# A change to a kernel

A Trainium2 kernel in raw Bass. Each change is traced through the code before it is run; then its result is given, and at the end why.

## The kernel

This version passes the check below.

~~~python
from contextlib import ExitStack
import concourse.bass as bass
from concourse import mybir
F32 = mybir.dt.float32
ALU = mybir.AluOpType
ACT = mybir.ActivationFunctionType
AX = mybir.AxisListType
P = 128
LN_EPS = 1e-5
L2_EPS = 1e-12
def build(nc, x, adj, w_u, diag_u, par_u, w_i, diag_i, par_i, gamma, beta, l2_w, l2_b, l3_w, l3_b, out):
    N, F = x.shape
    BLK = 512
    NB = N // BLK
    TB = BLK // P
    NT = N // P
    UB = diag_u.shape[0] // BLK
    UT = UB * TB
    SWEEPS = 6
    HEAD = (0,) + (SWEEPS - 1) * (2,)
    SLOW_ENDS = (1, 2)
    QUICK_ENDS = (3, 4)
    REACH = 12
    HOLD, HELD = (3, 5), 3
    HT = TB // 2
    RING, NAT, NAT_FAR = 12, 6, 2
    SLOTS = 16
    BLOCKS = NB * NB
    COLUMN = NB // 2
    assert NB % 2 == 0 and RING >= NB + 2 and RING + NAT - NAT_FAR == SLOTS
    at_dram = nc.dram_tensor("a_transposed", [NB, NB, P, TB * BLK], F32, kind="Internal").ap()
    a_blocks = adj.rearrange("(t p) j -> p t j", p=P)
    x_rows = x.rearrange("(t p) f -> p t f", p=P)
    out_rows = out.rearrange("(t p) f -> p t f", p=P)
    ctx = ExitStack()
    with ctx:
        def sb(name, shape, dt=F32):
            return ctx.enter_context(nc.sbuf_tensor(name, shape, dt))
        def pb(name):
            return ctx.enter_context(nc.psum_tensor(name, [P, BLK], F32))
        def sem(name):
            return ctx.enter_context(nc.semaphore(name))
        blk = sb("blk", [P, SLOTS, TB, BLK])
        rows = sb("rows", [P, NT, F])
        part = sb("part", [P, N])
        row_part = sb("row_part", [P, NT, NB])
        inv_deg = sb("inv_deg", [P, NT])
        u_rows = sb("u_rows", [P, TB, F])
        u_turned = sb("u_turned", [P, BLK])
        x_turned = u_turned[0:F, :]
        ta, tb_, tc, centred = (sb(f"temp{k}", [P, TB, F]) for k in range(4))
        stats = sb("stats", [P, TB, nc.vector.BN_STATS_DIM])
        mean_var = sb("mean_var", [P, TB, nc.vector.BN_AGGR_DIM])
        row_sum = sb("row_sum", [P, TB])
        power_in = sb("power_in", [P, TB])
        power_out = sb("power_out", [P, TB])
        ident = sb("ident", [P, P])
        ident2 = sb("ident2", [P, F])
        w0 = sb("w0", [F, 2, F])
        w2x = sb("w2x", [F, 2, F])
        w3x = sb("w3x", [F, 2, F])
        twice = sb("twice", [P, 4, F])
        diag_flat = sb("diag_flat", [NT, P])
        diag = sb("diag", [P, NT])
        par = sb("par", [P, 2, 2])
        par_prod = sb("par_prod", [P, 2])
        vec = sb("vec", [P, 4, F])
        minus_half = sb("minus_half", [P, TB])
        with nc.sbuf_tensor("nat_far", [P, NAT_FAR, TB, BLK], F32) as nat_far, \
                nc.sbuf_tensor("e", [P, NT, F], F32) as e_rows:
            pass
        vectors = sb("vectors", [P, NT, 2, F])
        base = sb("base", [P, NT, F])
        ps_t = [pb(f"ps_turn{k}") for k in range(TB)]
        ps_u = [pb(f"ps_u{k}") for k in range(2)]
        ps_h = [pb(f"ps_h{k}") for k in range(2)]
        back = [ps[:, 0:TB * F].rearrange("p (t f) -> p t f", t=TB) for ps in ps_u]
        ps_both = ps_u
        ps_own = [ps_h, [ps_u[0], ps_t[2]]]
        yw = [[ps_t[n][:, k * TB * F:(k + 1) * TB * F].rearrange("p (t f) -> p t f", t=TB) for k in range(2)]
              for n in range(2)]
        ps_xt = ps_t[3]
        xw = ps_t[2][:, :].rearrange("p (t f) -> p t f", t=TB)
        ps_xt_in = ps_h[0]
        xw_in = ps_h[1][:, 0:TB * F].rearrange("p (t f) -> p t f", t=TB)
        consts_loaded = sem("consts_loaded")
        weights_loaded = sem("weights_loaded")
        x_first_loaded = sem("x_first_loaded")
        x_loaded = sem("x_loaded")
        ident_ready = sem("ident_ready")
        diag_turned = sem("diag_turned")
        xt_ready = sem("xt_ready")
        xt_copied = sem("xt_copied")
        xw_ready = sem("xw_ready")
        xw_used = sem("xw_used")
        nat_loaded = [sem(f"nat_loaded{k}") for k in range(NAT)]
        nat_summed = sem("nat_summed")
        u_added = sem("u_added")
        u_copied = sem("u_copied")
        u_back = sem("u_back")
        u_ready = sem("u_ready")
        turned = sem("turned")
        at_evacuated = sem("at_evacuated")
        at_stored = [sem(f"at_stored{k}") for k in range(RING)]
        multiplied = sem("multiplied")
        h_added = sem("h_added")
        last_h_done = sem("last_h_done")
        hy_ready = sem("hy_ready")
        raw_loaded = [sem(f"raw_loaded{k}") for k in range(SLOTS)]
        block_done = sem("block_done")
        own_copied = sem("own_copied")
        kept = sem("kept")
        y_added = sem("y_added")
        y_back = sem("y_back")
        y_used = sem("y_used")
        var_ready = sem("var_ready")
        pow_ready = sem("pow_ready")
        rows_ready = sem("rows_ready")
        out_ready = sem("out_ready")
        stored = sem("stored")
        block = ctx.enter_context(nc.Block())
        N_CONSTS, N_WEIGHTS = 6, 16
        N_ROOTS = 6 * NB
        BASES = (1, 2)
        def at(s, r):
            return NB - 1 - r if s % 2 == 0 else r
        BOTH, END, BEGIN = range(3)
        blocks = []
        after, mid, ahead = {}, {}, {}
        def then(what, s, r, where=None):
            after.setdefault(len(blocks), []).append((what, s, r))
            if where is not None:
                where.setdefault(len(blocks), []).append((what, s, r))
        for s in range(SWEEPS):
            head = HEAD[s]
            if s == SWEEPS - 1:
                for r in range(head + 1, NB):
                    blocks += [(s, r, q, END) for q in range(r)]
                    then("turn", s, r, mid)
                break
            if s == 0:
                for r in range(NB - 1):
                    blocks += [(s, r, q, BEGIN) for q in range(r + 1)]
                    then("keep", s, r)
                blocks += [(s, NB - 1, q, BEGIN) for q in range(NB - 1)]
            else:
                for c in range(head + 1):
                    for r in range(c, head + 1):
                        blocks += [(s, r, c, BEGIN)]
                        if r == c:
                            then("keep", s, r)
                    if c > 0:
                        blocks += [(s, head + 1, c - 1, BOTH)]
                blocks += [(s, head + 1, head, BOTH)]
                then("turn", s, head + 1, mid)
                for r in range(head + 2, NB - 1):
                    blocks += [(s, r, q, BOTH) for q in range(r - 1)] + [(s, r - 1, r - 1, BEGIN)]
                    then("keep", s, r - 1)
                    blocks += [(s, r, r - 1, BOTH)]
                    then("turn", s, r, mid)
                r = NB - 1
                blocks += [(s, r, q, BOTH) for q in range(r - 1)]
                for q in (r - 1, r) if s in SLOW_ENDS else (r, r - 1):
                    if q == r:
                        blocks += [(s, r - 1, r - 1, BEGIN)]
                        then("keep", s, r - 1)
                    else:
                        blocks += [(s, r, q, BOTH)]
                        then("turn", s, r, mid)
            after_head = HEAD[s + 1]
            blocks += [(s + 1, r, q, END) for r in range(after_head, 1, -1) for q in range(1, r)]
            blocks += [(s, NB - 1, NB - 1, BEGIN)]
            then("keep", s, NB - 1)
            then("turn", s + 1, 0, mid)
            blocks += [(s + 1, r, 0, END) for r in range(after_head, 0, -1)]
            for r in range(1, after_head + 1):
                then("turn", s + 1, r, ahead if s + 1 < SWEEPS - 1 else mid)
        turn_at = {(s, r): b for b, events in after.items() for what, s, r in events if what == "turn"}
        for s in BASES:
            for r in range(NB):
                if r < 4:
                    b = turn_at[s, 4] + 1 + r
                elif r < NB - 2:
                    b = turn_at[s, r + 1] + 3
                elif r == NB - 2:
                    b = turn_at[s, NB - 1]
                else:
                    b = turn_at[s + 1, 0] - 1
                mid.setdefault(b, []).append(("turn_x", s, r))
                mid.setdefault(b + 1, []).insert(0, ("times_x", s, r))
                after.setdefault(b, []).append(("copy_x", s, r))
                events = after.setdefault(b + 1, [])
                if ("turn", s + 1, 0) in events:
                    events.insert(events.index(("turn", s + 1, 0)), ("base", s, r))
                else:
                    events.append(("base", s, r))
        group = [("own" if which == BEGIN else "both", s, r) for s, r, q, which in blocks]
        def opens(b):
            return group[b] not in group[:b]
        def closes(b):
            return group[b] not in group[b + 1:]
        in_both = [(s, r) for s in range(1, SWEEPS - 1) for r in range(HEAD[s] + 1, NB)]
        def n_kept(s, r):
            return sum(k <= (s, r) for k in in_both)
        def nat_slot(n):
            return RING + n % NAT if n % NAT < NAT - NAT_FAR else None
        def nat(n):
            return nat_far[:, n % NAT - (NAT - NAT_FAR)] if nat_slot(n) is None else blk[:, nat_slot(n)]
        left_turned = {n % RING: n for n in range(BLOCKS - RING, BLOCKS)}
        left_nat = {nat_slot(n): n for n in range(BLOCKS - NAT, BLOCKS) if nat_slot(n) is not None}
        spans, span_of = [[(i, NB - 1), []] for i in range(NB)], []
        for b, (s, r, q, which) in enumerate(blocks):
            key = at(s, r), at(s, q)
            found = [n for n in range(len(spans)) if spans[n][0] == key
                     and (n < NB and not spans[n][1]
                          or spans[n][1] and (b - spans[n][1][-1] <= REACH or s in HOLD and q < r <= HELD))]
            if found:
                spans[found[-1]][1].append(b)
                span_of.append(found[-1])
            else:
                span_of.append(len(spans))
                spans.append([key, [b]])
        slot_of = [(BLOCKS - NB + i) % RING for i in range(NB)]
        last_use = [0] * SLOTS
        for slot in range(SLOTS):
            if slot in left_nat:
                last_use[slot] = left_nat[slot] - 2 * BLOCKS
            elif left_turned[slot] < BLOCKS - NB:
                last_use[slot] = left_turned[slot] - BLOCKS
            else:
                last_use[slot] = spans[left_turned[slot] % NB][1][-1]
        loads = []
        load_no = [0] * NB
        for key, its in spans[NB:]:
            slot = min(range(SLOTS), key=lambda n: last_use[n])
            assert last_use[slot] < its[0]
            slot_of.append(slot)
            loads.append((key, slot, last_use[slot]))
            load_no.append(sum(1 for l in loads if l[1] == slot))
            last_use[slot] = its[-1]
        def raw(slot):
            return blk[:, slot]
        def half(k):
            return slice(k % 2 * F, (k % 2 + 1) * F)
        def y_parts(s, r):
            return slice(0, P) if s == SWEEPS - 1 or r <= HEAD[s] else half(s - 1)
        @block.sync
        def _(sp):
            sp.dma_start(rows[:, 0:TB, :], x_rows[:, 0:TB, :]).then_inc(x_first_loaded, 16)
            for dst, src in ((par[:, 0, :], par_u.partition_broadcast(P)),
                             (par[:, 1, :], par_i.partition_broadcast(P)), (w0[:, 1, :], w_i)):
                sp.dma_start(dst, src).then_inc(consts_loaded, 16)
            for n in range(BLOCKS):
                j, i = divmod(n, NB)
                if n >= NAT:
                    sp.wait_ge(turned, TB * (n - NAT + 1))
                    sp.wait_ge(u_added, n - NAT + 1)
                    sp.wait_ge(nat_summed, n - NAT + 1)
                sp.dma_start(nat(n), a_blocks[:, i * TB:(i + 1) * TB, j * BLK:(j + 1) * BLK])\
                    .then_inc(nat_loaded[n % NAT], 16)
                if n == 0:
                    sp.dma_start(rows[:, TB:NT, :], x_rows[:, TB:NT, :]).then_inc(x_loaded, 16)
            n_there = [0] * RING
            def wait_stored(n):
                if n_there[n % RING] < n // RING + 1:
                    n_there[n % RING] = n // RING + 1
                    sp.wait_ge(at_stored[n % RING], 16 * n_there[n % RING])
            for (i, j), slot, b in loads:
                wait_stored(NB * j + i)
                if slot < RING:
                    wait_stored(left_turned[slot])
                if b >= 0:
                    sp.wait_ge(block_done, b + 1)
                elif slot < RING:
                    sp.wait_ge(multiplied, left_turned[slot] + 1)
                else:
                    sp.wait_ge(turned, TB * (left_nat[slot] + 1))
                    sp.wait_ge(u_added, left_nat[slot] + 1)
                    sp.wait_ge(nat_summed, left_nat[slot] + 1)
                sp.dma_start(raw(slot).rearrange("p t n -> p (t n)"), at_dram[i, j])\
                    .then_inc(raw_loaded[slot], 16)
            for r in range(NB):
                sp.wait_ge(out_ready, r + 1)
                i = at(SWEEPS - 1, r)
                sp.dma_start(out_rows[:, i * TB:(i + 1) * TB, :], rows[:, i * TB:(i + 1) * TB, :])\
                    .then_inc(stored, 16)
            sp.wait_ge(stored, 16 * NB)
        @block.gpsimd
        def _(pool):
            nc.gpsimd.memset(ident[:, :], 0.0).then_inc(ident_ready, 1)
            pool.wait_ge(ident_ready, 1)
            nc.gpsimd.affine_select(out=ident[:, :], in_=ident[:, :], compare_op=ALU.not_equal, fill=1.0,
                                    base=0, pattern=[[-1, P]], channel_multiplier=1).then_inc(ident_ready, 1)
            with pool.Fori(0, N_ROOTS) as n:
                pool.wait_ge(var_ready, n + 1)
                nc.gpsimd.tensor_tensor(power_out[:, :], power_in[:, :], minus_half[:, :], ALU.pow)\
                    .then_inc(pow_ready, 1)
        @block.scalar
        def _(act):
            def const(dst, src, loaded=consts_loaded):
                act.dma_start(dst, src).then_inc(loaded, 16)
            const(diag_flat[0:UT, :], diag_u.rearrange("(t p) -> t p", p=P))
            const(diag_flat[UT:NT, :], diag_i.rearrange("(t p) -> t p", p=P))
            const(w0[:, 0, :], w_u)
            act.wait_ge(nat_loaded[0], 16)
            for k, v in enumerate((gamma, beta, l2_b, l3_b)):
                const(vec[:, k, :], v.partition_broadcast(P), weights_loaded)
            const(w2x[:, 0, :], l2_w[0:F, :], weights_loaded)
            const(w2x[:, 1, :], l2_w[F:2 * F, :], weights_loaded)
            const(w3x[:, 0, :], l3_w[0], weights_loaded)
            const(w3x[:, 1, :], l3_w[2], weights_loaded)
            for h in range(2):
                half = slice(h * F, (h + 1) * F)
                const(twice[half, 0, :], l2_w[F:2 * F, :], weights_loaded)
                for k in range(1, 4):
                    const(twice[half, k, :], l3_w[k], weights_loaded)
            def store(n):
                j, i = divmod(n, NB)
                act.wait_ge(at_evacuated, TB * (n + 1))
                act.dma_start(at_dram[i, j], blk[:, n % RING].rearrange("p t n -> p (t n)"))\
                    .then_inc(at_stored[n % RING], 16)
            for n in range(BLOCKS):
                if n >= RING:
                    act.wait_ge(multiplied, n - RING + 1)
                    act.wait_ge(at_stored[n % RING], 16 * (n // RING))
                for t in range(TB):
                    act.wait_ge(turned, TB * n + t + 1)
                    nc.scalar.activation(blk[:, n % RING, t, :], ps_t[t][:, :], ACT.Copy)\
                        .then_inc(at_evacuated, 1)
                    if t == 0 and n % 2 == 1:
                        store(n - 1)
                if n % 2 == 1:
                    store(n)
            def keep_own(b, s, r):
                act.wait_ge(block_done, b)
                act.wait_ge(y_back, NB * s + r + 1)
                i = at(s, r)
                nc.scalar.activation(part[:, i * BLK:(i + 1) * BLK], ps_own[s == 0][r % 2][:, :],
                                     ACT.Copy).then_inc(own_copied, 1)
            for b in sorted(after):
                for what, s, r in after[b]:
                    if what == "keep":
                        keep_own(b, s, r)
                    if what == "copy_x":
                        if (s, r) > (BASES[0], 0):
                            act.wait_ge(xw_ready, NB * s + r)
                        act.wait_ge(xt_ready, NB * s + r + 1)
                        nc.scalar.activation(x_turned, ps_xt[0:F, :], ACT.Copy).then_inc(xt_copied, 1)
        @block.tensor
        def _(pe):
            pe.wait_ge(ident_ready, 2)
            pe.wait_ge(consts_loaded, 16 * N_CONSTS)
            pe.matmul(ps_u[1][:, 0:NT], diag_flat[:, :], ident[0:NT, 0:NT], start=True, stop=True)\
                .then_inc(diag_turned, 1)
            pe.wait_ge(x_first_loaded, 16)
            def turn_x_in(i):
                if i > 0:
                    pe.wait_ge(xt_copied, i)
                    pe.wait_ge(x_loaded, 16)
                for t in range(TB):
                    mm = pe.transpose(ps_xt_in[0:F, t * P:(t + 1) * P], rows[:, i * TB + t, :], ident[:, :])
                mm.then_inc(xt_ready, 1)
            def times_w(i):
                pe.wait_ge(xt_copied, i + 1)
                if i > 0:
                    pe.wait_ge(xw_used, i)
                for t in range(TB):
                    mm = pe.matmul(xw_in[:, t, :], x_turned[:, t * P:(t + 1) * P], w0[:, int(i >= UB), :],
                                   start=True, stop=True)
                mm.then_inc(xw_ready, 1)
            def turn_block(n):
                pe.wait_ge(nat_loaded[n % NAT], 16 * (n // NAT + 1))
                for t in range(TB):
                    if n > 0:
                        pe.wait_ge(at_evacuated, TB * (n - 1) + t + 1)
                    for c in range(TB):
                        mm = pe.transpose(ps_t[t][:, c * P:(c + 1) * P], nat(n)[:, c, t * P:(t + 1) * P],
                                          ident[:, :])
                    mm.then_inc(turned, 1)
            def u_part(n):
                j, i = divmod(n, NB)
                pe.wait_ge(nat_loaded[n % NAT], 16 * (n // NAT + 1))
                if j == 0:
                    pe.wait_ge(xw_used, i + 1)
                elif j > 1 and i == 0:
                    pe.wait_ge(u_ready, j - 1)
                for c in range(TB):
                    mm = pe.matmul(ps_u[j % 2][half(c), :], e_rows[:, i * TB + c, :], nat(n)[:, c, :],
                                   start=i == 0 and c < 2, stop=i == NB - 1 and c >= TB - 2)
                mm.then_inc(u_added, 1)
            def u_turn_back(j):
                pe.wait_ge(u_copied, j + 1)
                for t in range(TB):
                    mm = pe.matmul(back[j % 2][:, t, :], u_turned[:, t * P:(t + 1) * P], ident2[:, :],
                                   start=True, stop=True)
                mm.then_inc(u_back, 1)
            def h_part(n):
                pe.wait_ge(u_ready, n // NB + 1)
                pe.wait_ge(at_evacuated, TB * (n + 1))
                if n > 1:
                    pe.wait_ge(h_added, n - 1)
                for t in range(TB):
                    mm = pe.matmul(ps_h[n % 2][half(t), :], u_rows[:, t, :], blk[:, n % RING, t, :],
                                   start=t < 2, stop=t >= TB - 2)
                mm.then_inc(multiplied, 1)
            for i in range(2):
                turn_x_in(i)
                times_w(i)
            for p in range(COLUMN):
                turn_block(2 * p)
                for i in (2 * p + 2, 2 * p + 3):
                    if i < NB:
                        turn_x_in(i)
                    if i % 2 == 0:
                        turn_block(2 * p + 1)
                    if i < NB:
                        times_w(i)
                u_part(2 * p)
                u_part(2 * p + 1)
            for p in range(COLUMN, BLOCKS // 2):
                u_part(2 * p)
                u_part(2 * p + 1)
                if p % COLUMN == 0:
                    u_turn_back(p // COLUMN - 1)
                turn_block(2 * p)
                turn_block(2 * p + 1)
                h_part(2 * p - NB)
                h_part(2 * p + 1 - NB)
            u_turn_back(NB - 1)
            pe.wait_ge(u_ready, NB)
            as_it_is = ident2[:, :]
            TURN = (None, (as_it_is,), (twice[:, 0, :],), (as_it_is, twice[:, 1, :]),
                    (as_it_is, twice[:, 2, :]), (twice[:, 3, :],))
            def turn(s, r):
                i, n = at(s, r), NB * s + r
                if r > 0:
                    pe.wait_ge(y_added, (NB - 1) * (s - 1) + r)
                else:
                    pe.wait_ge(own_copied, NB * s)
                    if n_kept(s - 1, NB - 1) > 0:
                        pe.wait_ge(kept, n_kept(s - 1, NB - 1))
                pe.wait_ge(y_used, n - 1)
                for k, weights in enumerate(TURN[s]):
                    for t in range(TB):
                        mm = pe.matmul(yw[n % 2][k][:, t, :], part[:, i * BLK + t * P:i * BLK + (t + 1) * P],
                                       weights, start=True, stop=True)
                mm.then_inc(y_back, 1)
            def turn_x(s, r):
                pe.wait_ge(rows_ready, NB * s + r + 1)
                if (s, r) > (BASES[0], 0):
                    pe.wait_ge(xt_copied, NB * s + r)
                for t in range(TB):
                    mm = pe.transpose(ps_xt[0:F, t * P:(t + 1) * P], vectors[:, at(s, r) * TB + t, s % 2, :],
                                      ident[:, :])
                mm.then_inc(xt_ready, 1)
            def times_x(s, r):
                pe.wait_ge(xt_copied, NB * s + r + 1)
                if (s, r) > (BASES[0], 0):
                    pe.wait_ge(xw_used, NB * s + r)
                else:
                    pe.wait_ge(own_copied, NB)
                weights = w2x[:, :, :].rearrange("p k f -> p (k f)") if s == 1 else w3x[:, 0, :]
                for t in range(TB):
                    mm = pe.matmul(xw[:, t, 0:(2 if s == 1 else 1) * F], x_turned[:, t * P:(t + 1) * P],
                                   weights, start=True, stop=True)
                mm.then_inc(xw_ready, 1)
            DO = {"turn": turn, "turn_x": turn_x, "times_x": times_x}
            def multiply_block(b):
                for what, s, r in ahead.get(b, ()):
                    DO[what](s, r)
                s, r, q, which = blocks[b]
                if load_no[span_of[b]] > 0:
                    pe.wait_ge(raw_loaded[slot_of[span_of[b]]], 16 * load_no[span_of[b]])
                if which != BEGIN:
                    pe.wait_ge(rows_ready, NB * s - q)
                if which != END:
                    pe.wait_ge(rows_ready, NB * s + q + 1)
                start, stop = opens(b), closes(b)
                if start and group[b][0] == "own":
                    if NB * s + r > 1:
                        pe.wait_ge(own_copied, NB * s + r - 1)
                elif start:
                    ps, pr = (s, r - 2) if r > 2 else (s - 1, NB - (2 if r == 2 else 1))
                    if ps > 0:
                        pe.wait_ge(y_added, (NB - 1) * (ps - 1) + pr)
                        if n_kept(ps, pr) > 0:
                            pe.wait_ge(kept, n_kept(ps, pr))
                    elif r == 2:
                        pe.wait_ge(own_copied, NB - 1)
                bank = ps_own[s == 0][r % 2] if which == BEGIN else ps_both[r % 2]
                tiles = raw(slot_of[span_of[b]])
                for t in range(TB):
                    if t == HT:
                        for what, s_then, r_then in mid.get(b, ()):
                            DO[what](s_then, r_then)
                    vs = vectors[:, at(s, q) * TB + t]
                    first, last = start and t == 0, stop and t == TB - 1
                    if which == BOTH:
                        left, acc = vs.rearrange("p h f -> p (h f)"), bank[:, :]
                    else:
                        k = s - 1 if which == END else s
                        left = vs[:, k % 2, :]
                        acc = bank[half(t), :]
                        first, last = start and t < 2, stop and t >= TB - 2
                    mm = pe.matmul(acc, left, tiles[:, t, :], start=first, stop=last)
                mm.then_inc(block_done, 1)
            def last_h_part(e):
                if e < 2:
                    pe.wait_ge(h_added, BLOCKS - NB + e - 1)
                else:
                    pe.wait_ge(hy_ready, e - 1)
                for t in range(TB):
                    mm = pe.matmul(ps_h[e % 2][half(t), :], u_rows[:, t, :],
                                   blk[:, (BLOCKS - 1 - e) % RING, t, :],
                                   start=t < 2, stop=t >= TB - 2)
                mm.then_inc(last_h_done, 1)
            row_0 = [[b for b in range(len(blocks)) if blocks[b][0] == 0 and blocks[b][1] == r]
                     for r in range(NB - 2)]
            pe.wait_ge(at_evacuated, TB * BLOCKS)
            last_h_part(0)
            for e in range(NB):
                i = NB - 1 - e
                pe.wait_ge(hy_ready, e + 1)
                if e > 1:
                    pe.wait_ge(y_used, e - 1)
                for t in range(TB):
                    mm = pe.matmul(yw[e % 2][0][:, t, :], part[:, i * BLK + t * P:i * BLK + (t + 1) * P], ident2[:, :],
                                   start=True, stop=True)
                mm.then_inc(y_back, 1)
                for k in range(1 if e == 0 else e + 2, min(e + 3, NB)):
                    last_h_part(k)
                for b in row_0[e - 1] if 1 <= e <= NB - 2 else ():
                    multiply_block(b)
            for b in range(len(row_0) * (len(row_0) + 1) // 2, len(blocks)):
                multiply_block(b)
            for what, s, r in mid.get(len(blocks), ()):
                DO[what](s, r)
        @block.vector
        def _(dve):
            V = nc.vector
            V.memset(minus_half[:, :], -0.5)
            dve.wait_ge(ident_ready, 2)
            dve.wait_ge(consts_loaded, 16 * N_CONSTS)
            V.tensor_tensor(ident2[:, :], ident[:, 0:F], ident[:, F:P], ALU.add)
            V.tensor_tensor(par_prod[:, :], par[:, :, 0], par[:, :, 1], ALU.mult)
            dve.drain()
            dve.wait_ge(diag_turned, 1)
            V.tensor_scalar(diag[:, 0:UT], ps_u[1][:, 0:UT], par_prod[:, 0:1], None, ALU.mult)
            V.tensor_scalar(diag[:, UT:NT], ps_u[1][:, UT:NT], par_prod[:, 1:2], None, ALU.mult)
            dve.drain()
            def make_e(i):
                tiles = slice(i * TB, (i + 1) * TB)
                dve.wait_ge(xt_ready, i + 1)
                V.tensor_copy(x_turned, ps_xt_in[0:F, :]).then_inc(xt_copied, 1)
                dve.wait_ge(xw_ready, i + 1)
                V.tensor_tensor(ta[:, :, :], xw_in,
                                diag[:, tiles].unsqueeze(2).broadcast_to([P, TB, F]), ALU.mult)
                dve.drain()
                V.tensor_tensor(e_rows[:, tiles, :], rows[:, tiles, :], ta[:, :, :], ALU.add).then_inc(xw_used, 1)
                dve.drain()
            def add_h(n):
                cols = slice(n % NB * BLK, (n % NB + 1) * BLK)
                dve.wait_ge(multiplied, n + 1)
                if n < NB:
                    V.tensor_copy(part[:, cols], ps_h[n % 2][:, :]).then_inc(h_added, 1)
                else:
                    V.tensor_tensor(part[:, cols], part[:, cols], ps_h[n % 2][:, :], ALU.add)\
                        .then_inc(h_added, 1)
            def copy_u(j):
                dve.wait_ge(u_added, NB * (j + 1))
                V.tensor_copy(u_turned[:, :], ps_u[j % 2][:, :]).then_inc(u_copied, 1)
            def copy_u_rows(j):
                dve.wait_ge(u_back, j + 1)
                V.tensor_copy(u_rows[:, :, :], back[j % 2]).then_inc(u_ready, 1)
            def sum_rows(n):
                j, i = divmod(n, NB)
                dve.wait_ge(nat_loaded[n % NAT], 16 * (n // NAT + 1))
                V.reduce_sum(row_part[:, i * TB:(i + 1) * TB, j], nat(n), AX.X).then_inc(nat_summed, 1)
            make_e(0)
            make_e(1)
            for p in range(COLUMN):
                for n in (2 * p, 2 * p + 1):
                    if n + 2 < NB:
                        make_e(n + 2)
                    sum_rows(n)
            copy_u(0)
            for p in range(COLUMN, BLOCKS // 2):
                sum_rows(2 * p)
                sum_rows(2 * p + 1)
                if p % COLUMN == 0:
                    copy_u_rows(p // COLUMN - 1)
                if p % COLUMN == COLUMN - 1:
                    copy_u(p // COLUMN)
                add_h(2 * p - NB)
                add_h(2 * p + 1 - NB)
            copy_u_rows(NB - 1)
            roots = [0]
            def ask_power():
                dve.drain().then_inc(var_ready, 1)
                roots[0] += 1
                return roots[0]
            def over_rows(v):
                return v.unsqueeze(2).broadcast_to([P, TB, F])
            def vec_rows(k):
                return vec[:, k, :].unsqueeze(1).broadcast_to([P, TB, F])
            def rows_of(t, i):
                return t[:, i * TB:(i + 1) * TB]
            def vectors_of(k, i):
                return rows_of(vectors, i)[:, :, k % 2, :]
            def centre(src):
                for t in range(TB):
                    V.bn_stats(stats[:, t, :], src[:, t, :])
                dve.drain()
                for t in range(TB):
                    V.bn_aggr(mean_var[:, t, :], stats[:, t, :])
                dve.drain()
                V.tensor_scalar(power_in[:, :], mean_var[:, :, 1], LN_EPS, None, ALU.add)
                root = ask_power()
                V.tensor_tensor(centred[:, :, :], src[:, :, :], over_rows(mean_var[:, :, 0]), ALU.subtract)
                return root
            def norm(src, dst, meanwhile=None):
                root = centre(src)
                dve.drain()
                if meanwhile is not None:
                    meanwhile()
                dve.wait_ge(pow_ready, root)
                V.tensor_tensor(dst, centred[:, :, :], over_rows(power_out[:, :]), ALU.mult)
                dve.drain()
            def end_l0(i, n, meanwhile=None, soon=None):
                x_i = rows_of(rows, i)
                dve.wait_ge(y_back, n + 1)
                root = centre(yw[n % 2][0])
                dve.drain().then_inc(y_used, 1)
                V.tensor_tensor(tb_[:, :, :], centred[:, :, :], vec_rows(0), ALU.mult)
                V.scalar_tensor_tensor(out=x_i, in0=x_i, scalar=2.0, in1=vec_rows(1), op0=ALU.mult, op1=ALU.add)
                dve.drain()
                dve.wait_ge(pow_ready, root)
                V.tensor_tensor(ta[:, :, :], tb_[:, :, :], over_rows(power_out[:, :]), ALU.mult)
                dve.drain()
                V.tensor_tensor(tb_[:, :, :], ta[:, :, :], x_i, ALU.add)
                dve.drain()
                norm(tb_, vectors_of(0, i), meanwhile)
                dve.drain().then_inc(rows_ready, 1)
            def end_l1(i, n, meanwhile=None, soon=None):
                x_i = vectors_of(0, i)
                V.tensor_scalar(tb_[:, :, :], x_i, 0.9, 1.0, ALU.mult, ALU.add)
                dve.wait_ge(y_back, n + 1)
                V.tensor_tensor(ta[:, :, :], yw[n % 2][0], x_i, ALU.mult)
                dve.drain().then_inc(y_used, 1)
                V.reduce_sum(row_sum[:, :], ta[:, :, :], AX.X)
                dve.drain()
                V.tensor_scalar(row_sum[:, :], row_sum[:, :], 0.01, None, ALU.mult)
                dve.drain()
                V.tensor_tensor(ta[:, :, :], tb_[:, :, :], over_rows(row_sum[:, :]), ALU.subtract)
                dve.drain()
                if soon is not None:
                    soon()
                norm(ta, vectors_of(1, i), meanwhile)
                dve.drain().then_inc(rows_ready, 1)
            def base_l2(i, n):
                dve.wait_ge(xw_ready, n + 1)
                V.tensor_tensor(ta[:, :, :], xw[:, :, F:2 * F], over_rows(rows_of(inv_deg, i)), ALU.mult)
                V.tensor_tensor(tb_[:, :, :], xw[:, :, 0:F], vec_rows(2), ALU.add)
                dve.drain().then_inc(xw_used, 1)
                V.tensor_tensor(rows_of(base, i), ta[:, :, :], tb_[:, :, :], ALU.add)
                dve.drain()
            def end_l2(i, n, meanwhile=None, soon=None):
                x_i = vectors_of(1, i)
                dve.wait_ge(y_back, n + 1)
                V.tensor_tensor(ta[:, :, :], yw[n % 2][0], over_rows(rows_of(inv_deg, i)), ALU.mult)
                dve.drain().then_inc(y_used, 1)
                V.tensor_tensor(tb_[:, :, :], ta[:, :, :], rows_of(base, i), ALU.add)
                dve.drain()
                V.scalar_tensor_tensor(out=ta[:, :, :], in0=tb_[:, :, :], scalar=0.0, in1=tb_[:, :, :],
                                       op0=ALU.max, op1=ALU.mult)
                V.tensor_scalar(tc[:, :, :], tb_[:, :, :], 0.0, None, ALU.max)
                dve.drain()
                if soon is not None:
                    soon()
                V.reduce_sum(row_sum[:, :], ta[:, :, :], AX.X)
                dve.drain()
                V.tensor_scalar(power_in[:, :], row_sum[:, :], L2_EPS * L2_EPS, None, ALU.max)
                root = ask_power()
                if meanwhile is not None:
                    meanwhile()
                dve.wait_ge(pow_ready, root)
                V.tensor_tensor(ta[:, :, :], tc[:, :, :], over_rows(power_out[:, :]), ALU.mult)
                dve.drain()
                V.tensor_tensor(tb_[:, :, :], ta[:, :, :], x_i, ALU.add)
                dve.drain()
                norm(tb_, vectors_of(2, i))
                dve.drain().then_inc(rows_ready, 1)
            def base_l3(i, n):
                dve.wait_ge(xw_ready, n + 1)
                V.tensor_tensor(ta[:, :, :], xw[:, :, 0:F], vec_rows(3), ALU.add)
                dve.drain().then_inc(xw_used, 1)
                V.tensor_tensor(rows_of(base, i), ta[:, :, :], vectors_of(2, i), ALU.add)
                dve.drain()
            def end_t1(i, n, meanwhile=None, soon=None):
                dve.wait_ge(y_back, n + 1)
                V.tensor_copy(vectors_of(3, i), yw[n % 2][0]).then_inc(rows_ready, 1)
                V.tensor_tensor(rows_of(base, i), yw[n % 2][1], rows_of(base, i), ALU.add)
                dve.drain().then_inc(y_used, 1)
            def end_t2(i, n, meanwhile=None, soon=None):
                total = rows_of(base, i)
                dve.wait_ge(y_back, n + 1)
                V.scalar_tensor_tensor(out=vectors_of(4, i), in0=yw[n % 2][0], scalar=2.0, in1=vectors_of(2, i),
                                       op0=ALU.mult, op1=ALU.subtract).then_inc(rows_ready, 1)
                V.scalar_tensor_tensor(out=total, in0=yw[n % 2][1], scalar=2.0, in1=total,
                                       op0=ALU.mult, op1=ALU.add)
                dve.drain().then_inc(y_used, 1)
            def end_l3(i, n, meanwhile=None, soon=None):
                dve.wait_ge(y_back, n + 1)
                V.scalar_tensor_tensor(out=ta[:, :, :], in0=yw[n % 2][0], scalar=2.0, in1=rows_of(base, i),
                                       op0=ALU.mult, op1=ALU.add)
                dve.drain().then_inc(y_used, 1)
                norm(ta, rows_of(rows, i), meanwhile)
                dve.drain().then_inc(out_ready, 1)
            ENDS = (None, end_l1, end_l2, end_t1, end_t2, end_l3)
            def add_last_h(e):
                cols = slice((NB - 1 - e) * BLK, (NB - e) * BLK)
                dve.wait_ge(last_h_done, e + 1)
                V.tensor_tensor(part[:, cols], part[:, cols], ps_h[e % 2][:, :], ALU.add)
                dve.drain().then_inc(hy_ready, 1)
            def add_ahead(e):
                for k in range(1 if e == 0 else e + 2, min(e + 3, NB)):
                    add_last_h(k)
            add_last_h(0)
            dve.wait_ge(weights_loaded, 16 * N_WEIGHTS)
            for e in range(NB):
                end_l0(NB - 1 - e, e, lambda: add_ahead(e))
            V.reduce_sum(inv_deg[:, :], row_part[:, :, :], AX.X)
            V.tensor_tensor(w3x[:, 0, :], w3x[:, 0, :], w3x[:, 1, :], ALU.subtract)
            V.tensor_tensor(twice[:, 1, :], twice[:, 1, :], twice[:, 3, :], ALU.subtract)
            dve.drain()
            V.tensor_scalar(inv_deg[:, :], inv_deg[:, :], 1.0, 1.0, ALU.add, ALU.max)
            dve.drain()
            V.reciprocal(inv_deg[:, :], inv_deg[:, :])
            dve.drain()
            def add_y(s, r):
                i = at(s, r)
                if r <= HEAD[s]:
                    dve.wait_ge(block_done, turn_at[s, 1])
                else:
                    dve.wait_ge(block_done, turn_at[s, r])
                dve.wait_ge(own_copied, NB * s - r)
                cols, parts = slice(i * BLK, (i + 1) * BLK), y_parts(s, r)
                V.tensor_tensor(part[parts, cols], part[parts, cols], ps_both[r % 2][parts, :], ALU.add)\
                    .then_inc(y_added, 1)
            keep_at = {(s, r): b for b, events in after.items() for what, s, r in events if what == "keep"}
            def keep_both(s, r):
                i = at(s, r)
                dve.wait_ge(block_done, keep_at[s, r])
                dve.wait_ge(own_copied, NB * s + r + 1)
                cols, parts = slice(i * BLK, (i + 1) * BLK), half(s)
                V.tensor_tensor(part[parts, cols], part[parts, cols], ps_both[r % 2][parts, :], ALU.add)\
                    .then_inc(kept, 1)
            for b in sorted(after):
                for what, s, r in after[b]:
                    i, n = at(s, r), NB * s + r
                    if what == "keep" and (s, r) in in_both and not (s in SLOW_ENDS and r == NB - 2):
                        keep_both(s, r)
                    if what == "base":
                        (base_l2 if s == 1 else base_l3)(i, n)
                    if what == "turn":
                        early = range(1, HEAD[s] + 1)
                        def first_rows():
                            for k in early:
                                add_y(s, k)
                        if r > 0 and r not in early:
                            add_y(s, r)
                        if r == 0 and s in QUICK_ENDS:
                            ENDS[s](i, n)
                            first_rows()
                        elif r == NB - 1 and s in SLOW_ENDS:
                            ENDS[s](i, n, soon=lambda: keep_both(s, r - 1))
                        else:
                            ENDS[s](i, n, first_rows if r == 0 else None)
_INS = ["x", "adj", "L0_gnn_W_u", "L0_gnn_diag_u", "L0_gnn_par_u", "L0_gnn_W_i", "L0_gnn_diag_i", "L0_gnn_par_i",
        "L0_gnn_ln_gamma", "L0_gnn_ln_beta", "L2_gnn_W", "L2_gnn_b", "L3_gnn_weight", "L3_gnn_bias"]
def kernel(**inputs):
    import numpy as np
    import concourse.bacc as bacc
    from concourse.bass_utils import run_bass_kernel_spmd
    nc = bacc.Bacc("TRN2", target_bir_lowering=False, num_devices=1)
    arrays, args = {}, []
    for name in _INS:
        a = np.ascontiguousarray(inputs[name])
        arrays[f"in_{name}"] = a
        args.append(nc.dram_tensor(f"in_{name}", a.shape, mybir.dt.from_np(a.dtype), kind="ExternalInput").ap())
    out = nc.dram_tensor("out_0", arrays["in_x"].shape, F32, kind="ExternalOutput").ap()
    build(nc, *args, out)
    r = run_bass_kernel_spmd(nc, [arrays], core_ids=[0])
    return r.results[0]["out_0"]
~~~

## The check

Each version is built for the chip and then run in the instruction-level simulator with its race detector on. The run must end, and the outputs must be finite and agree with the reference within bounds. A version can fail by a data race, a semaphore race, a deadlock, NaN or inf, wrong values, a read of memory that it has not written, or a refusal by the build. The simulator fills memory that was never written with NaN and refuses most reads of bytes that still belong to an earlier tile. The race detector takes semaphore waits and drains, with what follows from them, as order. Queue order serves between TensorE's matmuls and transposes, except in the row-tile case below; on another engine it does not order a compute instruction's write after an earlier compute instruction's read, whatever the distance. It also counts as data races, when nothing orders them, two engines on one PSUM bank and 32-partition quadrant, reads included; two matmuls from different row tiles of one tiling mode into one bank and quadrant; and two Pool instructions in which different Q7 cores both read or both write the same 16 partitions, the cores being counted from each operand's start partition. A wait on an engine's compute instruction covers its earlier compute instructions. Most reads of SBUF or PSUM bytes last written under another tensor's name are refused, padding included.

## Change 1, to the kernel above

~~~diff
--- before.py
+++ after.py
@@ -110,6 +110,7 @@
         block_done = sem("block_done")
         own_copied = sem("own_copied")
         kept = sem("kept")
+        own_added = sem("own_added")
         y_added = sem("y_added")
         y_back = sem("y_back")
         y_used = sem("y_used")
@@ -144,29 +145,23 @@
                     then("keep", s, r)
                 blocks += [(s, NB - 1, q, BEGIN) for q in range(NB - 1)]
             else:
-                for c in range(head + 1):
-                    for r in range(c, head + 1):
-                        blocks += [(s, r, c, BEGIN)]
-                        if r == c:
-                            then("keep", s, r)
-                    if c > 0:
-                        blocks += [(s, head + 1, c - 1, BOTH)]
-                blocks += [(s, head + 1, head, BOTH)]
-                then("turn", s, head + 1, mid)
-                for r in range(head + 2, NB - 1):
-                    blocks += [(s, r, q, BOTH) for q in range(r - 1)] + [(s, r - 1, r - 1, BEGIN)]
-                    then("keep", s, r - 1)
+                def diagonal(rows):
+                    for r in rows:
+                        blocks.append((s, r, r, BEGIN))
+                        then("keep", s, r)
+                for c in range(head):
+                    diagonal([c])
+                    blocks += [(s, r, c, BEGIN) for r in range(c + 1, head + 1)]
+                late = [head]
+                for r in range(head + 1, NB):
+                    blocks += [(s, r, q, BOTH) for q in range(r - 1)]
+                    if r % 2 == 1 and head + 2 < r < NB - 1:
+                        diagonal(late)
+                        late = []
                     blocks += [(s, r, r - 1, BOTH)]
                     then("turn", s, r, mid)
-                r = NB - 1
-                blocks += [(s, r, q, BOTH) for q in range(r - 1)]
-                for q in (r - 1, r) if s in SLOW_ENDS else (r, r - 1):
-                    if q == r:
-                        blocks += [(s, r - 1, r - 1, BEGIN)]
-                        then("keep", s, r - 1)
-                    else:
-                        blocks += [(s, r, q, BOTH)]
-                        then("turn", s, r, mid)
+                    late.append(r)
+                diagonal(late[:-1])
             after_head = HEAD[s + 1]
             blocks += [(s + 1, r, q, END) for r in range(after_head, 1, -1) for q in range(1, r)]
             blocks += [(s, NB - 1, NB - 1, BEGIN)]
@@ -310,10 +305,9 @@
             const(w3x[:, 0, :], l3_w[0], weights_loaded)
             const(w3x[:, 1, :], l3_w[2], weights_loaded)
             for h in range(2):
-                half = slice(h * F, (h + 1) * F)
-                const(twice[half, 0, :], l2_w[F:2 * F, :], weights_loaded)
+                const(twice[half(h), 0, :], l2_w[F:2 * F, :], weights_loaded)
                 for k in range(1, 4):
-                    const(twice[half, k, :], l3_w[k], weights_loaded)
+                    const(twice[half(h), k, :], l3_w[k], weights_loaded)
             def store(n):
                 j, i = divmod(n, NB)
                 act.wait_ge(at_evacuated, TB * (n + 1))
@@ -335,7 +329,8 @@
                 act.wait_ge(block_done, b)
                 act.wait_ge(y_back, NB * s + r + 1)
                 i = at(s, r)
-                nc.scalar.activation(part[:, i * BLK:(i + 1) * BLK], ps_own[s == 0][r % 2][:, :],
+                parts = half(s - 1) if (s, r) in in_both else slice(0, P)
+                nc.scalar.activation(part[parts, i * BLK:(i + 1) * BLK], ps_own[s == 0][r % 2][parts, :],
                                      ACT.Copy).then_inc(own_copied, 1)
             for b in sorted(after):
                 for what, s, r in after[b]:
@@ -438,7 +433,7 @@
                 else:
                     pe.wait_ge(own_copied, NB * s)
                     if n_kept(s - 1, NB - 1) > 0:
-                        pe.wait_ge(kept, n_kept(s - 1, NB - 1))
+                        pe.wait_ge(own_added, n_kept(s - 1, NB - 1))
                 pe.wait_ge(y_used, n - 1)
                 for k, weights in enumerate(TURN[s]):
                     for t in range(TB):
@@ -479,6 +474,9 @@
                 if start and group[b][0] == "own":
                     if NB * s + r > 1:
                         pe.wait_ge(own_copied, NB * s + r - 1)
+                        n_added = n_kept(s, r - 2) if r > 1 else n_kept(s - 1, NB - 2 + r)
+                        if n_added > 0:
+                            pe.wait_ge(own_added, n_added)
                 elif start:
                     ps, pr = (s, r - 2) if r > 2 else (s - 1, NB - (2 if r == 2 else 1))
                     if ps > 0:
@@ -749,17 +747,19 @@
                     .then_inc(y_added, 1)
             keep_at = {(s, r): b for b, events in after.items() for what, s, r in events if what == "keep"}
             def keep_both(s, r):
-                i = at(s, r)
+                cols, parts = slice(at(s, r) * BLK, (at(s, r) + 1) * BLK), half(s)
+                dve.wait_ge(y_back, NB * s + r + 1)
+                V.tensor_copy(part[parts, cols], ps_both[r % 2][parts, :]).then_inc(kept, 1)
+            def add_own(s, r):
+                cols, parts = slice(at(s, r) * BLK, (at(s, r) + 1) * BLK), half(s)
                 dve.wait_ge(block_done, keep_at[s, r])
-                dve.wait_ge(own_copied, NB * s + r + 1)
-                cols, parts = slice(i * BLK, (i + 1) * BLK), half(s)
-                V.tensor_tensor(part[parts, cols], part[parts, cols], ps_both[r % 2][parts, :], ALU.add)\
-                    .then_inc(kept, 1)
+                V.tensor_tensor(part[parts, cols], part[parts, cols], ps_own[0][r % 2][parts, :], ALU.add)\
+                    .then_inc(own_added, 1)
             for b in sorted(after):
                 for what, s, r in after[b]:
                     i, n = at(s, r), NB * s + r
-                    if what == "keep" and (s, r) in in_both and not (s in SLOW_ENDS and r == NB - 2):
-                        keep_both(s, r)
+                    if what == "keep" and (s, r) in in_both and not (s in SLOW_ENDS and r == NB - 3):
+                        add_own(s, r)
                     if what == "base":
                         (base_l2 if s == 1 else base_l3)(i, n)
                     if what == "turn":
@@ -773,9 +773,11 @@
                             ENDS[s](i, n)
                             first_rows()
                         elif r == NB - 1 and s in SLOW_ENDS:
-                            ENDS[s](i, n, soon=lambda: keep_both(s, r - 1))
+                            ENDS[s](i, n, soon=lambda: add_own(s, r - 2))
                         else:
                             ENDS[s](i, n, first_rows if r == 0 else None)
+                        if (s, r) in in_both:
+                            keep_both(s, r)
 _INS = ["x", "adj", "L0_gnn_W_u", "L0_gnn_diag_u", "L0_gnn_par_u", "L0_gnn_W_i", "L0_gnn_diag_i", "L0_gnn_par_i",
         "L0_gnn_ln_gamma", "L0_gnn_ln_beta", "L2_gnn_W", "L2_gnn_b", "L3_gnn_weight", "L3_gnn_bias"]
 def kernel(**inputs):
~~~

### Trace

1. Hunks in order.
- A semaphore `own_added` is declared.
- The block list of sweeps 1 to 4 changes: diagonals are gathered in `late` and emitted by `diagonal`.
- The ScalarE block's local `half` is dropped in favour of `half(h)`.
- `keep_own` copies only `half(s - 1)` of `ps_own` for rows in `in_both`.
- `turn(s, 0)` waits `own_added` in place of `kept`.
- "own" openers gain an `own_added` wait.
- `keep_both` becomes a VectorE copy of `ps_both` into `part`, and `add_own` adds `ps_own[0]` to `part`.
- The event loop calls `add_own` at "keep" events, moves the `soon` case from row NB-2 to NB-3, and calls `keep_both` after each END of a row in `in_both`.

2. Sizes. `ident[:, 0:F]` plus `ident[:, F:P]` gives F = 64, and TB = 4. N is not printed. NB is even and at most 10. The condition `head + 2 < r < NB - 1` with odd r can only be met for NB of at least 8, so NB = 8 is traced. HEAD is 2 for s ≥ 1, and `in_both` is s = 1..4, r = 3..7.

3. Block list of one sweep: (0,0), (1,0), (2,0), (1,1), (2,1), then row 3 with `late=[2,3]`, then row 4 with `late=[2,3,4]`. Call T the first block of row 5. T..T+3 are (5,0)..(5,3), T+4 is (2,2), T+5 is (3,3), T+6 is (4,4), T+7 is (5,4). Rows 6 and 7 follow, then (5,5), (6,6), then (s+1,2,1) END, then (7,7). Every pair appears once. `diagonal` runs inside its own iteration, so its closure sees the right `s`.

4. Is `half` still callable inside the ScalarE block? The local assignment is gone, so the outer function is found. `half(0)` and `half(1)` give 0:64 and 64:128 as before. Closed.

5. Does the arithmetic hold? The old form was part = own in both halves plus ps_both in `half(s)`. The new form is own in `half(s-1)` by ScalarE, and ps_both then own in `half(s)` by VectorE. The sum is the same. Both start partitions are 0 or 64, and `add_own` has one PSUM input, which is legal.

6. Are the own banks freed in time? (4,4) reopens `ps_h[0]` after (2,2), waiting `own_copied >= 8s+3`. (5,5) waits own_copied 8s+4 and own_added n_kept(s,3). (6,6) waits n_kept(s,4), and (7,7) waits n_kept(s,5). Row (s+1,0) waits n_kept(s,6), and (s+1,1) waits n_kept(s,7). Each names the previous user of that bank. ScalarE and VectorE may read one `ps_h` bank together, but in partitions 0-63 and 64-127, which are different quadrants. The Trainium skill's PSUM page puts collisions at bank and quadrant. Closed.

7. Are the shared banks freed? Opener (5,0) waits kept n_kept(s,3), and `keep_both(s,3)` follows END 3. Opener (s+1,1,0) waits for `keep_both(s,7)`. `keep_both` waits `y_back`, so `part` has been read by the turn and the group is closed. Closed.

8. Deadlock in `soon`? In END(s,7) for s = 1, 2, `add_own(s,5)` waits for block (5,5). That block needs rows_ready 8s+6 and own_added for row 3, both earlier on VectorE. Its middle runs turn(s,7), already fed by `add_y(s,7)`. No cycle. `turn(s+1,0)` needs own_added of row 7, which needs only block (7,7). No cycle.

9. Slot choice: `assert last_use[slot] < its[0]` depends on the reordered spans. Their full simulation is not done here; the early diagonals lie within REACH or take new loads, and the 16 slots look adequate. This stays a small residual risk.

10. Is `part` ordered from `keep_both` to `add_own`? Both run on VectorE, the second reading in place what the first wrote. The Trainium skill's Vector engine page says the automatic pipeline flush does not make a same-engine read-after-write safe. Row 3: `keep_both(s,3)` is followed by END(s,4), whose `dve.drain().then_inc(y_used, 1)` or equivalent orders it. Row 5 lies before END 6 and row 6 before END 7. Closed for these.

11. Row 7. For s = 3, 4, block (7,7) waits own_added of row 5. `add_own(s,5)` stands after `keep_both(s,7)`, and a wait covers the engine's earlier instructions, so block_done carries the order. For s = 1, 2, `add_own(s,5)` is inside END 7, before the copy, but base(s,6) lies at turn_at[s,7]+1 and drains. Closed.

12. Row 4. For s = 1, 2, bases of rows 0..3 fall at T+2..T+5, and their drains stand between `keep_both(s,4)` and `add_own(s,4)` at T+7. For s = 3, 4, `BASES = (1, 2)` gives none. The VectorE stream at s = 3 is:
- END `end_t1`, ending in a drain;
- `V.tensor_copy(part[parts, cols], ...)` for row 4, inc `kept`;
- wait block_done keep_at[3,3], then `add_own(3,3)`;
- wait block_done keep_at[3,4], then `add_own(3,4)` reading the row 4 columns.
No drain stands between the copy and that read.

13. Does block_done at (4,4) imply the copy? (4,4) waits `rows_ready >= 8s+5`, which END(s,4) raises before the copy. Its own_added value is n_kept(s,2), the previous sweep's total. own_copied 8s+3 comes from ScalarE, which waits on y_back and block_done. The last `kept` waited for is row 3's, at (5,0); row 4's is first waited for at (6,0), after T+7. turn(s,4) in the middle of T waits on earlier y_added and y_used. Nothing names the copy. One instruction, `add_own(s,3)`, lies between; the same page says one intervening operation removed stale reads in a measurement, but the stated check takes waits and drains as order.

14. Ranking: the values and counts work out and no cycle appears. The unordered write and read of `part` for row 4 in sweeps 3 and 4 holds on every schedule. The doubt is whether queue distance of one instruction is accepted for a read after a write. The forecast is a data race on `part`, VectorE against VectorE.

Verdict before the run: it fails with a data race (chance of passing: 40 in 100).

### Result

The version failed with a data race.

~~~text
RaceCondition: Single-core race (core 0)
READ(part) without proper synchronization with prior op WRITE(part) which is DVE instruction #972, but this READ is only synchronized with DVE instructions through #971.
Prior Instruction I-10800 : DVE TensorCopy wait:S[y_back]>=35 out=[dt.float32@part_set+329728:[[5120, 64], [1, 512]]] in=[dt.float32@ps_u0_set+32768:[[512, 64], [1, 512]]]  update:S[kept]++1
Current Instruction I-10804 : DVE TensorTensor wait:S[block_done]>=193 out=[dt.float32@part_set+329728:[[5120, 64], [1, 512]]] in=[dt.float32@part_set+329728:[[5120, 64], [1, 512]], dt.float32@ps_h0_set+32768:[[512, 64], [1, 512]]] op=AluOpType.add  update:S[own_added]++1
~~~

## Trying a fix

Step 12 found it. The 5120-element `part` rows make NB 10, so `y_back>=35` is s = 3, r = 4; I-10804 is `add_own(3, 4)`. Row 6 has the same gap through `late = [5, 6]`. A drain in `keep_both` serves every row.

~~~diff
--- before.py
+++ after.py
@@ -751,4 +751,5 @@
                 dve.wait_ge(y_back, NB * s + r + 1)
                 V.tensor_copy(part[parts, cols], ps_both[r % 2][parts, :]).then_inc(kept, 1)
+                dve.drain()
             def add_own(s, r):
                 cols, parts = slice(at(s, r) * BLK, (at(s, r) + 1) * BLK), half(s)
~~~

Every `add_own` reads columns that an earlier `keep_both` wrote, and the drain now stands between them, for rows 4 and 6 of sweeps 3 and 4 as well. It waits only for issued VectorE work, so it adds no cycle, count or space. The opener waits on `own_added` and `kept` recount correctly for NB = 10. What remains is a second fault hidden in the later sweeps or wrong values. Chance of passing: 88 in 100.

The patched version passed the check.

The pass confirms that ordering `part` from `keep_both` to `add_own` clears the message, with no second fault behind it; the patched version was not run on a chip. The drain cures the fault but adds more order than needed: it also runs for rows and sweeps already drained. A wait on `kept` in `add_own` was another place. No run tested row 6 alone.

## Why change 1 failed

The rule comes from the stated check and the message: waits and drains order this read, not VectorE queue distance. The passing kernel had ScalarE write those bytes, guarded by `dve.wait_ge(own_copied, NB * s + r + 1)` ahead of the VectorE add.

On a chip likely only the checker objects: the Trainium skill's VectorE page measured that one intervening DVE op removes the stale read. That is a measurement, not a guarantee; this case was not run on a chip.

The trace in hindsight. Steps 12 and 13 decided it, with the right pair and cause.

False, from guessing NB:
- Step 2, "NB = 8 is traced": NB is 10, and `in_both` has r = 3..9.
- Step 3, "Rows 6 and 7 follow, then (5,5), (6,6)": these precede (7,6); (7,7), (8,8) come after (9,8), and the block after (s+1,2,1) is (9,9).
- Step 6, "Row (s+1,0) waits n_kept(s,6)": row 8; (s+1,1) waits for row 9. The own_copied values 8s+3 and 8s+4 are 10s+3 and 10s+4.
- Step 7, "`keep_both(s,7)`" for the (s+1,1,0) opener: row 9.
- Step 8, "`add_own(s,5)` waits for block (5,5)": `soon` calls `add_own(s, 7)` in END(s,9), and block (7,7) needs rows_ready 10s+8 and own_added of row 5. Its middle runs turn(s,9), not turn(s,7), and `add_y(s,9)` feeds it. `turn(s+1,0)` needs own_added of row 9, from block (9,9).
- Step 10, "row 6 before END 7": (6,6) precedes END 7, so sweeps 3 and 4 leave row 6 unordered too; the patched version's drain covers it.
- Step 11, "base(s,6)": base(s,8). Its argument fits row 9, with block (9,9) and `add_own(s,7)`; "`add_own(s,5)` stands after `keep_both(s,7)`" is false, since (5,5) precedes END 7. Row 7 itself is ordered by END 8.
- Step 13, "8s+5": 10s+5; its own_copied 8s+3 is 10s+3.

The first result settles step 14's queue-distance doubt and step 9's unfinished assert. The pass of the patched version bears out that the values and counts work out and that no cycle appears.

To carry over. When a change makes one VectorE instruction read what an earlier one wrote, as here where a sum is split into a write and a later read-modify-write, follow the stream between them for every sweep and row, and find a drain or a wait that implies the first write. Drains supplied by work present only in some sweeps do not cover the others.
